# A change to a kernel

A Trainium2 kernel in Tile for eight cores. Each change is traced through the code before it is run; then its result is given, and at the end why.

## The inputs

From the reference program:

~~~python
kernel_name = 'mk_adj_resnorm_d2_adj_64_15752b'
def setup_float32(seed: int = 0):
    np.random.seed(seed)
    _w = jnp.asarray
    def _rec_inputs():
        import jax
        import jax.numpy as jnp
        _gk = jax.random.key(0)
        x = -0.0005207 + 1.001 * jax.random.normal(jax.random.fold_in(_gk, 1), (16, 1024, 64), jnp.float32)
        _w = (1.0 + jnp.arange(1024, dtype=jnp.float32)) ** -0.5
        _w = _w / _w.mean()
        _pij = jnp.clip(0.015625 * _w[:, None] * _w[None, :], 0.0, 1.0)
        _a = jax.random.uniform(jax.random.fold_in(_gk, 2), (1024, 1024)) < _pij
        _a = jnp.logical_or(_a, jnp.swapaxes(_a, -1, -2))
        _a = jnp.logical_or(_a, jnp.eye(1024, dtype=bool))
        _af = _a.astype(jnp.float32)
        _af = _af * jax.random.uniform(jax.random.fold_in(_gk, 3), (1024, 1024), jnp.float32, 0.05, 1)
        adj = _af
        return x, adj
    x, adj = _rec_inputs()
    def _L0_gnn_setup():
        import jax, jax.numpy as jnp
        import numpy as np
        B, N, C_IN, C_OUT = (16, 2048, 64, 64)
        key = jax.random.key(0)
        ks = jax.random.split(key, 7)
        scale = 1.0 / np.sqrt(C_IN)
        return {'x': jax.random.normal(ks[0], (B, N, C_IN), dtype=jnp.float32), 'adj': jax.random.uniform(ks[1], (N, N), dtype=jnp.float32), 'Wq': jax.random.normal(ks[2], (C_OUT, C_IN), dtype=jnp.float32) * scale, 'bq': jax.random.normal(ks[3], (C_OUT,), dtype=jnp.float32) * scale, 'Wk': jax.random.normal(ks[4], (C_OUT, C_IN), dtype=jnp.float32) * scale, 'bk': jax.random.normal(ks[5], (C_OUT,), dtype=jnp.float32) * scale, 'Wv': jax.random.normal(ks[6], (C_OUT, C_IN), dtype=jnp.float32) * scale}
    _L0_gnn_all = _L0_gnn_setup()
    _L0_gnn_in = {k: v for k, v in _L0_gnn_all.items() if k in ('Wq', 'bq', 'Wk', 'bk', 'Wv', )}
    del _L0_gnn_all
    def _L1_gnn_setup():
        import jax, jax.numpy as jnp
        import numpy as np
        B, N, IN_SIZE, K, OUT = (32, 2048, 64, 2, 64)
        NUM_MATRICES = 2 * K + 1
        key = jax.random.key(0)
        k1, k2, k3, k4 = jax.random.split(key, 4)
        inputs_and_state = jax.random.normal(k1, (B, N, IN_SIZE), dtype=jnp.float32)
        support0 = jax.random.uniform(k2, (N, N), dtype=jnp.float32) / N
        support1 = jax.random.uniform(k3, (N, N), dtype=jnp.float32) / N
        fan_in, fan_out = (IN_SIZE * NUM_MATRICES, OUT)
        std = 1.414 * np.sqrt(2.0 / (fan_in + fan_out))
        weight = jax.random.normal(k4, (fan_in, fan_out), dtype=jnp.float32) * std
        bias = jnp.zeros((OUT,), dtype=jnp.float32)
        return {'inputs_and_state': inputs_and_state, 'support0': support0, 'support1': support1, 'weight': weight, 'bias': bias}
    _L1_gnn_all = _L1_gnn_setup()
    _L1_gnn_in = {k: v for k, v in _L1_gnn_all.items() if k in ('weight', 'bias', )}
    del _L1_gnn_all
    return {
        "x": x,
        "adj": adj,
        "L0_gnn_Wq": _L0_gnn_in["Wq"],
        "L0_gnn_bq": _L0_gnn_in["bq"],
        "L0_gnn_Wk": _L0_gnn_in["Wk"],
        "L0_gnn_bk": _L0_gnn_in["bk"],
        "L0_gnn_Wv": _L0_gnn_in["Wv"],
        "L1_gnn_weight": _L1_gnn_in["weight"],
        "L1_gnn_bias": _L1_gnn_in["bias"],
    }
def setup_inputs():
    return {k: jnp.asarray(v).astype(jnp.bfloat16) for k, v in setup_float32(0).items()}
~~~

## The kernel

This version passes the check below.

~~~python
from concourse import mybir
import concourse.bass as bass
from concourse.libnrt import CoreAddress, get_dma_mask_from_physical, logical_to_physical_core_id
from concourse.masks import make_identity
F32 = mybir.dt.float32
BF = mybir.dt.bfloat16
ACT = mybir.ActivationFunctionType
ALU = mybir.AluOpType
AX = mybir.AxisListType
GROUPS = (range(1, 4), range(4, 8))
def input_shard_spec():
    return {"x": (("core_a", "core_b", "hbm"), None, None)}
def kernel(tc, ins, outs):
    nc = tc.nc
    E = mybir.EngineType
    with (
        tc.tile_pool(name="const", bufs=1) as cp,
        tc.tile_pool(name="data", bufs=1) as dp,
        tc.tile_pool(name="small", bufs=2) as sp,
        tc.tile_pool(name="psM", bufs=1, space=bass.MemoryType.PSUM) as psM,
    ):
        adjT = [dp.tile([128, 8, 4, 128], BF, name=f"adjT{half}") for half in range(2)]
        every = [dp.tile([128, len(GROUPS[k % 2]), 256], BF, name=f"every{k}") for k in range(8)]
        with (
            tc.collective(replica_groups=[list(range(8))], shared_outs=[adjT[0][:], adjT[1][:], *(e[:] for e in every)], sems=11) as cc,
            tc.manual_schedule(engines={E.PE, E.DVE, E.Activation, E.Pool}),
        ):
            body(tc, ins, outs, cc, cp, dp, sp, psM, adjT, every)
def body(tc, ins, outs, cc, cp, dp, sp, psM, adjT, every):
    nc = tc.nc
    x, adj = ins["x"], ins["adj"]
    wq, wk, bk, wv = (ins["L0_gnn_" + k] for k in ("Wq", "Wk", "bk", "Wv"))
    w1, b1 = ins["L1_gnn_weight"], ins["L1_gnn_bias"]
    out = outs[0]
    ident = cp.tile([128, 128], BF, name="ident")
    make_identity(nc, ident[:])
    x_sb = dp.tile([128, 2, 8, 64], BF, name="x_sb")
    wqk = cp.tile([64, 3, 64], BF, name="wqk")
    bk_sb = cp.tile([64, 1], BF, name="bk_sb")
    w1_sb = cp.tile([128, 5, 64], BF, name="w1_sb")
    bias_bc = cp.tile([128, 64], BF, name="bias_bc")
    adj_sb = dp.tile([128, 1024], BF, name="adj_sb")
    xv = x.rearrange("b (p t) c -> p b t c", t=8)
    nc.sync.dma_start(out=x_sb[:, 0], in_=xv[:, 0])
    nc.scalar.dma_start(out=wqk[:, 0, :], in_=wq[:, :])
    nc.scalar.dma_start(out=wqk[:, 1, :], in_=wk[:, :])
    nc.scalar.dma_start(out=bk_sb[:, 0:1], in_=bk[:].rearrange("(p f) -> p f", f=1))
    pid = nc.sync.partition_id()
    nc.sync.dma_start(out=adj_sb[:], in_=adj.rearrange("(p t) m -> p t m", t=8)[:, bass.ds(pid, 1), :].rearrange("p t m -> p (t m)"))
    nc.sync.dma_start(out=x_sb[:, 1], in_=xv[:, 1])
    nc.sync.dma_start(out=wqk[:, 2, :], in_=wv[:, :])
    nc.scalar.preload_act_table_set("natural_log_exp_and_others")
    w1v = w1.rearrange("(k c) o -> c k o", c=64)
    nc.gpsimd.dma_start(out=w1_sb[0:64], in_=w1v)
    nc.gpsimd.dma_start(out=w1_sb[64:128], in_=w1v)
    nc.gpsimd.dma_start(out=bias_bc[:], in_=b1[:].rearrange("(f c) -> f c", f=1).broadcast_to([128, 64]))
    xz = [[dp.tile([128, 512], BF, name=f"xz{b}{h}") for h in range(2)] for b in range(2)]
    for b in range(2):
        for h in range(2):
            nc.gpsimd.memset(xz[b][h][64 - 64 * h : 128 - 64 * h, :], 0.0)
    warm = cp.tile([128, 512], BF, name="warm")
    nc.vector.memset(warm[:], 0.0)
    cen = cp.tile([128, 128], BF, name="cen")
    nc.vector.memset(cen[:], 0.0)
    nc.vector.memset(cen[0:64, 0:64], -1.0 / 64)
    nc.vector.memset(cen[64:128, 64:128], -1.0 / 64)
    ones2 = cp.tile([128, 128], BF, name="ones2")
    nc.vector.memset(ones2[:], 0.0)
    nc.vector.memset(ones2[0:64, 0:64], 1.0 / 64)
    nc.vector.memset(ones2[64:128, 64:128], 1.0 / 64)
    onesblk = cp.tile([128, 2], BF, name="onesblk")
    nc.vector.memset(onesblk[:], 0.0)
    nc.vector.memset(onesblk[0:64, 0:1], 1.0 / 64)
    nc.vector.memset(onesblk[64:128, 1:2], 1.0 / 64)
    eps = cp.tile([128, 1], F32, name="eps")
    nc.vector.memset(eps[:], 1e-5)
    wvblk = cp.tile([128, 128], BF, name="wvblk")
    nc.vector.memset(wvblk[:], 0.0)
    w3blk = cp.tile([128, 3, 128], BF, name="w3blk")
    nc.vector.memset(w3blk[:], 0.0)
    nc.vector.tensor_add(cen[:], cen[:], ident[:])
    at = cp.tile([128, 128], BF, name="at")
    dvec = cp.tile([128, 1], F32, name="dvec")
    xt = [dp.tile([128, 512], BF, name=f"xt{b}") for b in range(2)]
    gt = [dp.tile([128, 1024], BF, name=f"gt{b}") for b in range(2)]
    v_sb = dp.tile([128, 8, 2, 64], BF, name="v_sb")
    negm = cp.tile([128, 16], F32, name="negm")
    ssum = cp.tile([128, 16], F32, name="ssum")
    rsum = cp.tile([128, 16], F32, name="rsum")
    Ex = dp.tile([128, 16, 1024], BF, name="Ex")
    us = dp.tile([128, 16, 64], BF, name="us")
    u_sb = dp.tile([128, 2, 8, 64], F32, name="u_sb")
    slot = dp.tile([128, 2, 512], BF, name="slot")
    P = {}
    def bank(tag, dtype=F32, shape=(128, 512)):
        return psM.tile(list(shape), dtype, name=tag)
    def transpose_x(b, pst):
        P["xt"] = pst
        for i in range(4):
            nc.tensor.transpose(pst[:, i, :], x_sb[:, b, 2 * i : 2 * i + 2, :].rearrange("p h c -> p (h c)"), ident[:])
    def xt_out(b):
        nc.vector.tensor_copy(xt[b][:], P["xt"][:].rearrange("a t p -> a (t p)"))
        for h in range(2):
            nc.gpsimd.tensor_copy(xz[b][h][64 * h : 64 * h + 64, :], xt[b][64 * h : 64 * h + 64, :])
    def g_mm(b, h, psg):
        P["g", h] = psg
        nc.tensor.matmul(psg[:], lhsT=at[64 * h : 64 * h + 64, :], rhs=xt[b][64 * h : 64 * h + 64, :], start=True, stop=True)
    def g_out_act(b, h, lo, hi):
        nc.scalar.activation(gt[b][:, 512 * h + lo : 512 * h + hi], P["g", h][:, lo:hi], ACT.Identity, bias=dvec[:, 0:1])
    def g_out_dve(b, h, lo, hi):
        nc.vector.tensor_scalar(gt[b][:, 512 * h + lo : 512 * h + hi], P["g", h][:, lo:hi], dvec[:, 0:1], None, op0=ALU.add)
    def v_mm(b, tag):
        psv = P["v"] = bank(tag)
        for i in range(4):
            nc.tensor.matmul(psv[:, 128 * i : 128 * i + 128], lhsT=xt[b][:, 128 * i : 128 * i + 128], rhs=wvblk[:], start=True, stop=True, skip_group_check=True)
    def v_out(b):
        nc.scalar.copy(v_sb[:, :, b], P["v"][:].rearrange("p (t c) -> p t c", c=64))
    S = {}
    def heat(ps, n):
        nc.tensor.matmul(ps[:, 0:n], lhsT=warm[:, 0:128], rhs=warm[:, 0:n], start=True, stop=True)
    def s_mm(k, hot=0):
        b, t = divmod(k, 8)
        S[k] = ps = psS.tile([128, 1024], F32, name="S")
        col = 512 * (t % 2) + 128 * (t // 2)
        if hot:
            heat(ps, hot)
        for h in range(2):
            hs = slice(64 * h, 64 * h + 64) if k < 2 else slice(0, 128)
            nc.tensor.matmul(ps[:, 512 * h : 512 * h + 512], lhsT=gt[b][hs, col : col + 128], rhs=xz[b][h][:] if k > 1 else xt[b][hs, :], start=True, stop=True)
    def s_max(k):
        nc.vector.tensor_reduce(negm[:, k : k + 1], S[k][:], axis=AX.X, op=ALU.max, negate=True)
    def s_exp(k):
        nc.scalar.activation(Ex[:, k, :], S[k][:], ACT.Exp, bias=negm[:, k : k + 1], accum_out=ssum[:, k : k + 1])
    with tc.tile_pool(name="ps0", bufs=1, space=bass.MemoryType.PSUM) as ps0:
        t0 = [ps0.tile([128, 4, 128], BF, name="b0"), *(ps0.tile([128, 512], F32, name=f"b{k}") for k in range(1, 6))]
        for _ in range(5):
            heat(t0[3], 512)
        transpose_x(0, t0[0])
        xt_out(0)
        psw = t0[1]
        heat(t0[3], 256)
        for h in range(2):
            hs = slice(64 * h, 64 * h + 64)
            nc.tensor.matmul(psw[hs, 0:128], lhsT=wqk[:, 1], rhs=wqk[:, 0].unsqueeze(1).broadcast_to([64, 2, 64]), start=True, stop=True, skip_group_check=True)
        nc.vector.tensor_copy(at[:], psw[:, 0:128])
        heat(t0[3], 512)
        g_mm(0, 0, t0[4])
        g_mm(0, 1, t0[5])
        for h in range(2):
            hs = slice(64 * h, 64 * h + 64)
            nc.tensor.matmul(psw[hs, 192:193], lhsT=wqk[:, 0], rhs=bk_sb[:], start=True, stop=True, skip_group_check=True)
        nc.vector.tensor_copy(dvec[:], psw[:, 192:193])
        g_out_dve(0, 0, 0, 256)
        g_out_act(0, 1, 0, 256)
        g_out_dve(0, 0, 256, 512)
        def adj_block(half):
            pt = bank(("mm", "acc")[half], BF, (128, 4, 128))
            for t in range(4):
                nc.tensor.transpose(pt[:, t, :], adj_sb[:, 4 * half + t :: 8], ident[:])
            nc.scalar.copy(slot[:, half], pt[:].rearrange("m t n -> m (t n)"))
            if half == 0:
                g_out_act(0, 1, 256, 512)
            inc = cc.remote_dma_broadcast_einops(adjT[half][:].rearrange("m r t n -> m r (t n)"), slot[:, half], remote_sem=cc.sems[half], local_sem=cc.sems[10], repeat="R p f -> S p R f")
            cc.wait_inc(cc.sems[half], inc, acquire=[adjT[half][:]])
        adj_block(0)
        for h in range(2):
            hs = slice(64 * h, 64 * h + 64)
            nc.tensor.matmul(t0[2][hs, 0:64], lhsT=wqk[:, 2], rhs=cen[0:64, 0:64], start=True, stop=True, skip_group_check=True)
        for h in range(2):
            hs = slice(64 * h, 64 * h + 64)
            nc.scalar.copy(wvblk[hs, hs], t0[2][hs, 0:64])
    psS_cm = tc.tile_pool(name="psS", bufs=3, space=bass.MemoryType.PSUM, reuse_waits="tile")
    psS = psS_cm.__enter__()
    s_mm(0)
    s_max(0)
    adj_block(1)
    s_mm(1, 512)
    s_exp(0)
    transpose_x(1, bank("mm", BF, (128, 4, 128)))
    s_mm(2, 512)
    w3 = cp.tile([128, 4, 64], F32, name="w3")
    bias_c = cp.tile([128, 64], BF, name="bias_c")
    def w3_prep():
        w24 = cp.tile([128, 64], F32, name="w24")
        nc.gpsimd.tensor_add(w24[:], w1_sb[:, 2], w1_sb[:, 4])
        nc.gpsimd.tensor_add(w3[:, 0], w24[:], w24[:])
        nc.gpsimd.tensor_add(w3[:, 1], w1_sb[:, 1], w1_sb[:, 3])
        nc.gpsimd.tensor_sub(w3[:, 2], w1_sb[:, 0], w24[:])
        for h in range(2):
            hs = slice(64 * h, 64 * h + 64)
            nc.gpsimd.tensor_add(w3[hs, 2], w3[hs, 2], ident[hs, hs])
        nc.gpsimd.tensor_copy(w3[:, 3], bias_bc[:])
        fold = cp.tile([128, 4, 32], F32, name="fold")
        nc.gpsimd.tensor_add(fold[:], w3[:, :, 0:32], w3[:, :, 32:64])
        for n in (16, 8, 4, 2, 1):
            nc.gpsimd.tensor_add(fold[:, :, 0:n], fold[:, :, 0:n], fold[:, :, n : 2 * n])
        w3m = cp.tile([128, 4], F32, name="w3m")
        nc.gpsimd.tensor_scalar(w3m[:], fold[:, :, 0], 1.0 / 64, None, op0=ALU.mult)
        for k in range(3):
            for h in range(2):
                hs = slice(64 * h, 64 * h + 64)
                nc.gpsimd.tensor_scalar(w3blk[hs, k, hs], w3[hs, k], w3m[hs, k : k + 1], None, op0=ALU.subtract)
        nc.gpsimd.tensor_scalar(bias_c[:], w3[:, 3], w3m[:, 3:4], None, op0=ALU.subtract)
    ob = [dp.tile([128, 8, 64], BF, name=f"o{b}") for b in range(2)]
    biasb = bias_c[:].unsqueeze(1).broadcast_to([128, 8, 64])
    biasb4 = bias_c[:].unsqueeze(1).broadcast_to([128, 4, 64])
    def w3_mm(dst, lhs, k, start):
        for i in range(4):
            nc.tensor.matmul(dst[:, 128 * i : 128 * i + 128], lhsT=lhs[:, 128 * i : 128 * i + 128], rhs=w3blk[:, k], start=start and i == 0, stop=False, skip_group_check=True)
    def a_blk(tn, tm):
        return adjT[tm // 4][:, tn, tm % 4, :]
    def u_mm(b, half, tag, tns=range(8)):
        if half == 0 and tag:
            P["u", b] = bank(tag)
        for tn in tns:
            for tm in range(4 * half, 4 * half + 4):
                nc.tensor.matmul(P["u", b][:, 64 * tn : 64 * tn + 64], lhsT=a_blk(tn, tm), rhs=v_sb[:, tm, b], start=tn == tns[0] and tm == 0, stop=tm == 7, skip_group_check=True)
    def u_out(b, lo=0, hi=8):
        nc.scalar.copy(u_sb[:, b, lo:hi].rearrange("p t c -> p (t c)"), P["u", b][:, 64 * lo : 64 * hi])
    def recip(lo, hi):
        nc.vector.reciprocal(rsum[:, lo:hi], ssum[:, lo:hi])
    def us_pool(k):
        nc.gpsimd.tensor_scalar(us[:, k], u_sb[:, k // 8, k % 8], rsum[:, k : k + 1], None, op0=ALU.mult)
    def hop(dst, rhs, tms, tns, start):
        for k, tn in enumerate(tns):
            for tm in tms:
                nc.tensor.matmul(dst[:, 64 * k : 64 * k + 64], lhsT=a_blk(tn, tm), rhs=rhs[:, tm], start=start and k == 0 and tm == 0, stop=tm == 7, skip_group_check=True)
    def ln2(b, pv, lo, hi):
        n = hi - lo
        sq2 = sp.tile([128, n, 64], F32, name=f"sq2_{n}")
        ss = sp.tile([128, n], F32, name=f"ss_{n}")
        l2 = sp.tile([128, n], F32, name=f"l2_{n}")
        rs2 = sp.tile([128, n], F32, name=f"rs2_{n}")
        pv = pv.rearrange("p (t c) -> p t c", c=64)
        nc.scalar.activation(sq2[:], pv, ACT.Square)
        yield
        nc.vector.tensor_reduce(ss[:], sq2[:], axis=AX.X, op=ALU.add)
        nc.scalar.activation(l2[:], ss[:], ACT.Ln, bias=eps[:, 0:1], scale=1.0 / 64)
        nc.scalar.activation(rs2[:], l2[:], ACT.Exp, scale=-0.5)
        yield
        nc.vector.tensor_tensor(ob[b][:, lo:hi], pv, rs2[:].unsqueeze(2).broadcast_to([128, n, 64]), op=ALU.mult)
        send(b, lo, hi)
        yield
    ov = out.rearrange("(r b) (p t) c -> b p r (t c)", b=2, t=8)
    def send(b, lo, hi):
        piece = 2 * (2 * b + lo // 4)
        for arm in tc.SwitchCoreId(engines=[mybir.EngineType.Pool], n=128):
            base, rank = arm.logical - arm.logical % 8, arm.logical % 8
            phys = [logical_to_physical_core_id(base + r) for r in range(8)]
            masks = [get_dma_mask_from_physical(phys[r], phys[0]) for r in range(8)]
            to = CoreAddress.from_physical(phys[0])
            for k, ranks in enumerate(GROUPS):
                land, sem = every[piece + k], cc.sems[2 + piece + k]
                if rank in ranks:
                    cc.remote_dma(land[:, rank - ranks[0]], ob[b][:, lo:hi].rearrange("p t c -> p (t c)"), remote_sem=sem, pid=to.pnc, routing_id=to.rid, dma_engine_mask=masks[rank])
                elif rank == 0:
                    cc.wait_inc(sem, sum(masks[r].bit_count() for r in ranks), acquire=[land[:]])
    sq0 = dp.tile([128, 512], BF, name="sq0")
    yc0 = dp.tile([128, 512], BF, name="yc0")
    yn0 = dp.tile([128, 512], BF, name="yn0")
    lnv = dp.tile([128, 2, 8], F32, name="lnv")
    rstd = dp.tile([128, 2, 8], F32, name="rstd")
    zr = dp.tile([128, 2, 8, 64], F32, name="zr")
    z2 = dp.tile([128, 2, 8, 64], BF, name="z2")
    z1 = dp.tile([128, 2, 8, 64], F32, name="z1")
    zs = dp.tile([128, 2, 8, 64], F32, name="zs")
    z0 = dp.tile([128, 2, 8, 64], BF, name="z0")
    a1 = dp.tile([128, 2, 8, 64], BF, name="a1")
    def grp(ap):
        return ap.rearrange("p (t c) -> p t c", c=64)
    def av_nat(dst, ks, first, last):
        for k in ks:
            for t in range(8):
                lo = 512 * (t % 2) + 128 * (t // 2)
                nc.tensor.matmul(dst[:, 64 * t : 64 * t + 64], lhsT=Ex[:, k, lo : lo + 128], rhs=us[:, k], start=k == first and t == 0, stop=k == last, skip_group_check=True)
    def av0_nat(lo, hi, last):
        if lo == 0:
            P["nat0"] = bank("mm")
        av_nat(P["nat0"], range(lo, hi), 0, last)
    def yn0_out():
        nc.scalar.copy(yn0[:], P["nat0"][:])
    def av0_t(lo, hi):
        for k in range(lo, hi):
            for h in range(2):
                nc.tensor.matmul(P["acc0"][64 * h : 64 * h + 64, :], lhsT=us[:, k], rhs=Ex[:, k, 512 * h : 512 * h + 512], start=False, stop=k == 7, skip_group_check=True)
    def cen0():
        P["acc0"] = bank("acc")
        nc.tensor.matmul(P["acc0"][:], lhsT=cen[:], rhs=xt[0][:], start=True, stop=False, skip_group_check=True)
    def tr0():
        for i in range(4):
            nc.tensor.matmul(P["acc0"][:, 128 * i : 128 * i + 128], lhsT=yn0[:, 128 * i : 128 * i + 128], rhs=ident[:], start=False, stop=False, skip_group_check=True)
    def yc0_out():
        nc.vector.tensor_copy(yc0[:], P["acc0"][:])
    def sq0_out():
        nc.scalar.activation(sq0[:], P["acc0"][:], ACT.Square)
    def psv0_mm():
        P["psv0"] = bank("acc")
        for i in range(4):
            nc.tensor.matmul(P["psv0"][:, 2 * i : 2 * i + 2], lhsT=sq0[:, 128 * i : 128 * i + 128], rhs=onesblk[:], start=True, stop=True, skip_group_check=True)
    def pz0_mm(k):
        P["pz", k] = bank(("mm", "acc", "acc")[k])
        w3_mm(P["pz", k], yc0, k, True)
    def rstd_act(b, ps):
        nc.scalar.activation(lnv[:, b], ps[:, 0:8], ACT.Ln, bias=eps[:, 0:1])
        nc.scalar.activation(rstd[:, b], lnv[:, b], ACT.Exp, scale=-0.5)
    def z_out(b, dst, src, lo, hi):
        nc.vector.tensor_tensor(dst[:, b, lo:hi], grp(src[:])[:, lo:hi], rstd[:, b, lo:hi].unsqueeze(2).broadcast_to([128, hi - lo, 64]), op=ALU.mult)
    def z0_pool(dst, k):
        nc.scalar.copy(zr[:, k - 1].rearrange("p t c -> p (t c)"), P["pz", k][:])
        nc.gpsimd.tensor_tensor(dst[:, 0] if k == 1 else zr[:, 1], zr[:, k - 1], rstd[:, 0].unsqueeze(2).broadcast_to([128, 8, 64]), op=ALU.mult)
        if k == 2:
            nc.gpsimd.tensor_tensor(dst[:, 0], zr[:, 1], biasb, op=ALU.add)
    def hop1_0(tns):
        if tns[0] == 0:
            P["pa0"] = bank("mm")
        hop(P["pa0"][:, 64 * tns[0] : 64 * tns[-1] + 64], z2[:, 0], range(8), tns, tns[0] == 0)
    def a0_out():
        nc.vector.tensor_tensor(a1[:, 0], grp(P["pa0"][:]), z1[:, 0], op=ALU.add)
    def y0_mm(g, tns, first=False, last=False):
        if first:
            P["y0", g] = bank(("mm", "acc")[g])
        for tn in tns:
            hop(P["y0", g][:, 64 * tn - 256 * g : 64 * tn - 256 * g + 64], a1[:, 0], range(8), [tn], tn % 4 == 0)
        if last:
            nc.tensor.matmul(P["y0", g][:, 0:256], lhsT=ident[:], rhs=z0[:, 0, 4 * g : 4 * g + 4], start=False, stop=True, skip_group_check=True)
    def nop():
        pass
    def us_pools(lo, hi):
        for k in range(lo, hi):
            us_pool(k)
    def us_dve(k):
        nc.vector.tensor_scalar(us[:, k], u_sb[:, k // 8, k % 8], rsum[:, k : k + 1], None, op0=ALU.mult)
    lo4, hi4 = range(4), range(4, 8)
    fill = [
        (lambda: v_mm(0, "acc"), lambda: v_out(0), lambda: xt_out(1), nop),
        (lambda: (g_mm(1, 0, bank("mm")), g_mm(1, 1, bank("acc"))), lambda: g_out_act(1, 1, 0, 512), lambda: g_out_dve(1, 0, 0, 512), nop),
        (lambda: (u_mm(0, 0, "mm"), v_mm(1, "acc")), nop, nop, nop),
        (lambda: u_mm(0, 1, "mm"), lambda: v_out(1), nop, nop),
        (lambda: u_mm(1, 0, "acc", lo4), lambda: u_out(0), lambda: (recip(0, 4), us_pools(0, 4)), nop),
        (lambda: (u_mm(1, 1, "acc", lo4), av0_nat(0, 2, 4)), nop, lambda: (recip(4, 5), us_pools(4, 5), w3_prep()), nop),
        (lambda: av0_nat(2, 5, 4), lambda: u_out(1, 0, 4), lambda: (recip(5, 6), us_dve(5)), nop),
        (lambda: (cen0(), av0_t(5, 6)), yn0_out, lambda: (recip(6, 8), us_dve(6), us_dve(7)), nop),
        (lambda: (tr0(), av0_t(6, 8), s_mm(10)), nop, yc0_out, nop),
        (
            lambda: (u_mm(1, 0, "mm", hi4), u_mm(1, 1, None, hi4)),
            lambda: (sq0_out(), u_out(1, 4, 8), psv0_mm(), pz0_mm(0), rstd_act(0, P["psv0"])),
            nop,
            nop,
        ),
        (lambda: pz0_mm(1), nop, lambda: (z_out(0, z2, P["pz", 0], 0, 8), recip(8, 10), us_pools(8, 10)), nop),
        (lambda: hop1_0(range(0, 2)), lambda: z0_pool(z1, 1), lambda: (recip(10, 11), us_pools(10, 11)), nop),
        (lambda: hop1_0(range(2, 5)), nop, lambda: (recip(11, 12), us_pools(11, 12)), nop),
        (lambda: hop1_0(range(5, 8)), nop, lambda: (recip(12, 13), us_pools(12, 13)), nop),
        (nop, nop, lambda: (recip(13, 14), us_dve(13)), nop),
        (nop, nop, nop, nop),
    ]
    HOT = {}
    for k in range(16):
        pe, act0, dve, act1 = fill[k]
        pe()
        act0()
        if k + 3 < 16 and k + 3 != 10:
            s_mm(k + 3, HOT.get(k + 3, 0))
        if k + 1 < 16:
            s_max(k + 1)
        dve()
        if k + 1 < 16:
            s_exp(k + 1)
        act1()
    psS_cm.__exit__(None, None, None)
    with tc.tile_pool(name="psT", bufs=1, space=bass.MemoryType.PSUM, reuse_waits="tile") as psT:
        T = [psT.tile([128, 512], F32, name=f"t{k}") for k in range(6)]
        nat, acc1 = T[4], [T[2], T[3]]
        psv, pz2, pz1, pz0 = T[4], T[0], T[1], T[5]
        pa = acc1
        py = [T[1], T[5], T[4], T[0]]
        def av1(k):
            for q in range(2):
                for h in range(2):
                    nc.tensor.matmul(acc1[q][64 * h : 64 * h + 64, 0:256], lhsT=us[:, k], rhs=Ex[:, k, 512 * h + 256 * q : 512 * h + 256 * q + 256], start=False, stop=k == 15, skip_group_check=True)
        yn = dp.tile([128, 512], BF, name="yn")
        av_nat(nat, range(8, 14), 8, 13)
        for q in range(2):
            nc.tensor.matmul(acc1[q][:, 0:256], lhsT=cen[:], rhs=xt[1][:, 256 * q : 256 * q + 256], start=True, stop=False, skip_group_check=True)
        pz0_mm(2)
        recip(14, 15)
        us_dve(14)
        a0_out()
        av1(14)
        nc.scalar.copy(yn[:], nat[:])
        z0_pool(z0, 2)
        cc.wait_inc(cc.sems[10], 2 * nc.gpsimd.remote_dma_broadcast_local_sem_inc, acquire_for_writing=[slot[:]], block_collective=True)
        recip(15, 16)
        us_dve(15)
        for q in range(2):
            for i in range(2):
                nc.tensor.matmul(acc1[q][:, 128 * i : 128 * i + 128], lhsT=yn[:, 256 * q + 128 * i : 256 * q + 128 * i + 128], rhs=ident[:], start=False, stop=False, skip_group_check=True)
        av1(15)
        y0_mm(0, range(0, 3), first=True)
        yc = dp.tile([128, 2, 256], BF, name="yc")
        sq = dp.tile([128, 2, 256], BF, name="sq")
        for q in range(2):
            nc.vector.tensor_copy(yc[:, 1 - q], acc1[1 - q][:, 0:256])
            nc.scalar.activation(sq[:, q], acc1[q][:, 0:256], ACT.Square)
        for i in range(4):
            nc.tensor.matmul(psv[:, 2 * i : 2 * i + 2], lhsT=sq[:, i // 2, 128 * (i % 2) : 128 * (i % 2) + 128], rhs=onesblk[:], start=True, stop=True, skip_group_check=True)
        ycf = yc[:].rearrange("p q n -> p (q n)")
        w3_mm(pz2, ycf, 0, True)
        rstd_act(1, psv)
        y0_mm(0, range(3, 4))
        w3_mm(pz1, ycf, 1, True)
        w3_mm(pz0, ycf, 2, True)
        y0_mm(0, (), last=True)
        l0 = [ln2(0, P["y0", 0][:, 0:256], 0, 4)]
        z_out(1, z2, pz2, 0, 4)
        z_out(1, z2, pz2, 4, 8)
        next(l0[0])
        y0_mm(1, hi4, first=True, last=True)
        l0.append(ln2(0, P["y0", 1][:, 0:256], 4, 8))
        hop(pa[0], z2[:, 1], lo4, lo4, True)
        hop(pa[1], z2[:, 1], lo4, hi4, True)
        next(l0[0])
        z_out(1, z1, pz1, 0, 8)
        hop(pa[0], z2[:, 1], hi4, lo4, False)
        next(l0[0])
        z_out(1, zs, pz0, 0, 8)
        nc.gpsimd.tensor_tensor(z0[:, 1], zs[:, 1], biasb, op=ALU.add)
        next(l0[1])
        next(l0[1])
        def a1_out(g):
            nc.vector.tensor_tensor(a1[:, 1, 4 * g : 4 * g + 4], grp(pa[g][:, 0:256]), z1[:, 1, 4 * g : 4 * g + 4], op=ALU.add)
        a1_out(0)
        hop(pa[1], z2[:, 1], hi4, hi4, False)
        a1_out(1)
        next(l0[1])
        def y1_mm(g, tms, first=False, last=False):
            hop(py[g], a1[:, 1], tms, range(2 * g, 2 * g + 2), first)
            if last:
                nc.tensor.matmul(py[g][:, 0:128], lhsT=ident[:], rhs=z0[:, 1, 2 * g : 2 * g + 2], start=False, stop=True, skip_group_check=True)
        def ln2_pair(lo, split):
            pd, pa_ = py[lo // 2], py[lo // 2 + 1]
            ss = sp.tile([128, 4], F32, name="ss_p")
            l2 = sp.tile([128, 4], F32, name="l2_p")
            rs2 = sp.tile([128, 4], F32, name="rs2_p")
            sqa = sp.tile([128, 2, 64], F32, name="sqa")
            sqd = sp.tile([128, 2, 64], F32, name="sqd")
            nc.scalar.activation(sqd[:], grp(pd[:, 0:128]), ACT.Square)
            for j in range(2):
                nc.scalar.activation(sqa[:, j], pa_[:, 64 * j : 64 * j + 64], ACT.Square, accum_out=ss[:, 2 + j : 3 + j])
            yield
            nc.vector.tensor_reduce(ss[:, 0:2], sqd[:], axis=AX.X, op=ALU.add)
            nc.scalar.activation(l2[:], ss[:], ACT.Ln, bias=eps[:, 0:1], scale=1.0 / 64)
            nc.scalar.activation(rs2[:], l2[:], ACT.Exp, scale=-0.5)
            yield
            for j, ps in ((0, pd), (2, pa_))[0 : 1 if split else 2]:
                nc.vector.tensor_tensor(ob[1][:, lo + j : lo + j + 2], grp(ps[:, 0:128]), rs2[:, j : j + 2].unsqueeze(2).broadcast_to([128, 2, 64]), op=ALU.mult)
            for j in (2, 3) if split else ():
                nc.scalar.activation(ob[1][:, lo + j], pa_[:, 64 * j - 128 : 64 * j - 64], ACT.Copy, scale=rs2[:, j : j + 1])
            send(1, lo, lo + 4)
            yield
        for tms, first in ((lo4, True), (hi4, False)):
            for g in range(2):
                y1_mm(g, tms, first, not first)
        l1 = [ln2_pair(0, False), ln2_pair(4, True)]
        next(l1[0])
        next(l1[0])
        for g in range(2, 4):
            y1_mm(g, range(8), True, True)
        next(l1[0])
        next(l1[1])
        next(l1[1])
        next(l1[1])
    for arm in tc.SwitchCoreId(engines=[mybir.EngineType.SP], n=128):
        if arm.logical % 8 == 0:
            for piece in range(4):
                b, lo = divmod(4 * piece, 8)
                cols = slice(64 * lo, 64 * lo + 256)
                nc.sync.dma_start(out=ov[b][:, 0:1, cols], in_=ob[b][:, lo : lo + 4].rearrange("p t c -> p (t c)").unsqueeze(1))
                for k, ranks in enumerate(GROUPS):
                    nc.sync.dma_start(out=ov[b][:, ranks[0] : ranks[-1] + 1, cols], in_=every[2 * piece + k][:])
~~~

## The check

Each version is built for the chip and then run in the instruction-level simulator with its race detector on. The run must end, and the outputs must be finite and agree with the reference within bounds. A version can fail by a data race, a semaphore race, a deadlock, NaN or inf, wrong values, a read of memory that it has not written, or a refusal by the build. The simulator fills memory that was never written with NaN and refuses most reads of bytes that still belong to an earlier tile. Tile gives a tile its slot at its first write; tiles of one tag take their slots in the order in which the code first writes them, while other ready work may be reordered; a deadlock over slots is found when the kernel is built.

## Change 1, to the kernel above

~~~diff
--- before.py
+++ after.py
@@ -180,6 +180,7 @@
     s_mm(2, 512)
     w3 = cp.tile([128, 4, 64], F32, name="w3")
     bias_c = cp.tile([128, 64], BF, name="bias_c")
+    w3m = cp.tile([128, 4], F32, name="w3m")
     def w3_prep():
         w24 = cp.tile([128, 64], F32, name="w24")
         nc.gpsimd.tensor_add(w24[:], w1_sb[:, 2], w1_sb[:, 4])
@@ -194,8 +195,8 @@
         nc.gpsimd.tensor_add(fold[:], w3[:, :, 0:32], w3[:, :, 32:64])
         for n in (16, 8, 4, 2, 1):
             nc.gpsimd.tensor_add(fold[:, :, 0:n], fold[:, :, 0:n], fold[:, :, n : 2 * n])
-        w3m = cp.tile([128, 4], F32, name="w3m")
         nc.gpsimd.tensor_scalar(w3m[:], fold[:, :, 0], 1.0 / 64, None, op0=ALU.mult)
+    def w3_centre():
         for k in range(3):
             for h in range(2):
                 hs = slice(64 * h, 64 * h + 64)
@@ -333,24 +334,24 @@
     lo4, hi4 = range(4), range(4, 8)
     fill = [
         (lambda: v_mm(0, "acc"), lambda: v_out(0), lambda: xt_out(1), nop),
-        (lambda: (g_mm(1, 0, bank("mm")), g_mm(1, 1, bank("acc"))), lambda: g_out_act(1, 1, 0, 512), lambda: g_out_dve(1, 0, 0, 512), nop),
+        (lambda: (g_mm(1, 0, bank("mm")), g_mm(1, 1, bank("acc"))), lambda: g_out_act(1, 1, 0, 512), lambda: (g_out_dve(1, 0, 0, 512), w3_prep()), nop),
         (lambda: (u_mm(0, 0, "mm"), v_mm(1, "acc")), nop, nop, nop),
         (lambda: u_mm(0, 1, "mm"), lambda: v_out(1), nop, nop),
         (lambda: u_mm(1, 0, "acc", lo4), lambda: u_out(0), lambda: (recip(0, 4), us_pools(0, 4)), nop),
-        (lambda: (u_mm(1, 1, "acc", lo4), av0_nat(0, 2, 4)), nop, lambda: (recip(4, 5), us_pools(4, 5), w3_prep()), nop),
+        (lambda: (u_mm(1, 1, "acc", lo4), av0_nat(0, 2, 4)), nop, lambda: (recip(4, 5), us_pools(4, 5), w3_centre()), nop),
         (lambda: av0_nat(2, 5, 4), lambda: u_out(1, 0, 4), lambda: (recip(5, 6), us_dve(5)), nop),
-        (lambda: (cen0(), av0_t(5, 6)), yn0_out, lambda: (recip(6, 8), us_dve(6), us_dve(7)), nop),
-        (lambda: (tr0(), av0_t(6, 8), s_mm(10)), nop, yc0_out, nop),
+        (lambda: (cen0(), av0_t(5, 6)), yn0_out, lambda: (recip(6, 7), us_dve(6)), nop),
+        (lambda: (tr0(), av0_t(6, 8)), nop, lambda: (recip(7, 8), us_dve(7)), nop),
+        (lambda: u_mm(1, 0, "mm", hi4), lambda: (sq0_out(), psv0_mm(), u_mm(1, 1, None, hi4)), yc0_out, nop),
         (
-            lambda: (u_mm(1, 0, "mm", hi4), u_mm(1, 1, None, hi4)),
-            lambda: (sq0_out(), u_out(1, 4, 8), psv0_mm(), pz0_mm(0), rstd_act(0, P["psv0"])),
             nop,
+            lambda: (u_out(1, 4, 8), pz0_mm(0), rstd_act(0, P["psv0"]), pz0_mm(1)),
+            lambda: (recip(8, 10), us_pools(8, 10)),
             nop,
         ),
-        (lambda: pz0_mm(1), nop, lambda: (z_out(0, z2, P["pz", 0], 0, 8), recip(8, 10), us_pools(8, 10)), nop),
-        (lambda: hop1_0(range(0, 2)), lambda: z0_pool(z1, 1), lambda: (recip(10, 11), us_pools(10, 11)), nop),
-        (lambda: hop1_0(range(2, 5)), nop, lambda: (recip(11, 12), us_pools(11, 12)), nop),
-        (lambda: hop1_0(range(5, 8)), nop, lambda: (recip(12, 13), us_pools(12, 13)), nop),
+        (nop, nop, lambda: (z_out(0, z2, P["pz", 0], 0, 8), recip(10, 11), us_pools(10, 11)), nop),
+        (lambda: hop1_0(range(0, 3)), lambda: z0_pool(z1, 1), lambda: (recip(11, 12), us_pools(11, 12)), nop),
+        (lambda: hop1_0(range(3, 8)), nop, lambda: (recip(12, 13), us_pools(12, 13)), nop),
         (nop, nop, lambda: (recip(13, 14), us_dve(13)), nop),
         (nop, nop, nop, nop),
     ]
@@ -359,7 +360,7 @@
         pe, act0, dve, act1 = fill[k]
         pe()
         act0()
-        if k + 3 < 16 and k + 3 != 10:
+        if k + 3 < 16:
             s_mm(k + 3, HOT.get(k + 3, 0))
         if k + 1 < 16:
             s_max(k + 1)
~~~

### Trace

1. The diff, hunk by hunk.
 - Hunk 1 creates `w3m` (tag "w3m", pool `const`, [128, 4] F32) outside `w3_prep`.
 - Hunk 2 removes the inner `w3m` and splits the tail, which writes `w3blk` and `bias_c`, into `w3_centre`.
 - Hunk 3 rewrites `fill`:
   - `w3_prep` goes to entry 1 and `w3_centre` to entry 5.
   - Entry 7 loses `us_dve(7)` and narrows `recip(6, 8)` to `recip(6, 7)`. Entry 8 gains `recip(7, 8), us_dve(7)` and loses `s_mm(10)` and `yc0_out`.
   - Entry 9 holds `u_mm(1, 0, "mm", hi4)`, `sq0_out`, `psv0_mm`, `u_mm(1, 1, None, hi4)` and `yc0_out`.
   - Entry 10 holds `u_out(1, 4, 8)`, `pz0_mm(0)`, `rstd_act`, `pz0_mm(1)` and the reciprocals for 8 and 9.
   - Later hops and scalings move. The PSUM tags touched are "mm", "acc" and "S".
 - Hunk 4 drops the exception `k + 3 != 10`, so the loop issues `s_mm(10)`.

2. Is the `w3m` move sound? `nc.gpsimd.tensor_scalar(w3m[:], fold[:, :, 0], ...)` stays in `w3_prep`, called at k=1. The readers are in `w3_centre`, called at k=5. The name now lives in `body`, so the closure finds it. Both run on Pool, and Tile tracks the read after write. `w3` is likewise defined outside and written at k=1. The inputs `w1_sb`, `bias_bc` and `ident` were loaded or built at the top. `w3blk` is first read by `w3_mm` through `pz0_mm(0)` at k=10, and `bias_c` later still, so each has its writer first. All operands are in SBUF, which Pool may use.

3. Does `fill` still hold 16 entries of four? Entries 0 to 8 are one-liners, entry 9 is the new one-liner, and entry 10 is the multi-line tuple. That tuple reads `nop`, the `u_out` lambda, the `recip(8, 10)` lambda, `nop`. Entries 11, 12, 13, 14 and 15 follow. The count is 16, and `pe, act0, dve, act1 = fill[k]` unpacks every one.

4. Is `s_mm(10)` issued once, and does its slot come free? The loop at k=7 calls `s_mm(10)`, and entry 8 no longer does. Tag "S" has bufs=3, so S[10] takes the slot of S[7], whose last reader is `s_exp(7)`, written at k=6. First trip: k=0 issues `s_mm(3)`, which takes the slot of S[0], and `s_exp(0)` precedes the loop. Last: `s_mm(15)` at k=12 follows `s_exp(12)` at k=11. The slots come free in order.

5. Each trip runs `pe()`, `act0()`, `s_mm(k+3)`, `s_max(k+1)`, `dve()`, `s_exp(k+1)`. So everything in `pe` of entry k is written before anything in `dve` of entry k. Each reader of `us` must therefore find its writer in an earlier entry.
 - k=5 `av0_nat(0, 2, 4)` reads us[0] and us[1]. They are written by `us_pools(0, 4)` at k=4.
 - k=6 `av0_nat(2, 5, 4)` reads us[2], us[3] and us[4]. The last is written by `us_pools(4, 5)` at k=5.
 - k=7 `av0_t(5, 6)` reads us[5], written by `us_dve(5)` at k=6.
 - k=8 `av0_t(6, 8)` runs `for k in range(6, 8)`, so it reads us[6] and us[7]. us[6] comes from `us_dve(6)` at k=7.

6. Who writes us[7] before that read? Entry 7's `dve` is now `(recip(6, 7), us_dve(6))`. Entry 8's `pe` is `(tr0(), av0_t(6, 8))`, and entry 8's `dve` is `(recip(7, 8), us_dve(7))`. At k=8 the matmul `lhsT=us[:, k]` with k=7 is written in `pe()`, and `nc.vector.tensor_scalar(us[:, k], ...)` for k=7 comes afterwards in `dve()`. No other line writes us[:, 7]: `us_pools(0, 4)` covers 0 to 3, `us_pools(4, 5)` covers 4, and the later calls cover 8 and up. No memset touches `us`. Tag "us" is in pool `data` with bufs=1, and no earlier tile there gave the slot data.

7. Could the tracker turn the order round? It derives dependencies from the order of the code: a read traced first and a write traced second is a write after read. `us_dve(7)` then waits for the matmul, not the reverse. The two accesses are ordered, so this is no race, but the matmul meets bytes never written. Both its passes (h=0 and h=1) use that operand.

8. What follows from those bytes? The simulator fills them with NaN, and the matmul would put NaN into all of `P["acc0"]`, then `yc0`, `z2` and batch 0's outputs. The read itself comes before any such value in an output.

9. Remaining place: does the "acc" bank deadlock at k=9? `psv0_mm()` calls `bank("acc")` before `yc0_out`, the last reader of acc0. PE's first write to `psv0` must wait for `yc0_out` on DVE. Before that, DVE has `us_dve(7)`, waiting on the earlier `av0_t`, and `s_max(10)`, waiting on `s_mm(10)` from k=7, ahead of `psv0_mm` on PE. Of PE's work, `yc0_out` needs only matmuls of k=7 and k=8. No DVE instruction before it waits on PE work behind `psv0_mm`, so there is no cycle. `sq0_out` and `yc0_out` read one bank on two engines, a pairing the Trainium skill's PSUM page says collides; Tile orders same-bank pairs.

10. Remaining moves at k=10 to 13.
 - `u_out(1, 4, 8)` reads the "mm" tile filled at k=9, before `pz0_mm(0)` takes "mm".
 - `pz0_mm(1)` takes "acc" after `rstd_act` has read `psv0`.
 - `z_out` at k=11 reads pz 0 and writes `z2`. `hop1_0(range(0, 3))` at k=12 then takes "mm" and reads `z2`.
 - `z0_pool(z1, 1)` at k=12 reads pz 1 in "acc" before any later owner.
 - `us_pools(12, 13)` at k=13 reads u_sb t=4, written at k=10, and `recip(12, 13)` before it reads ssum[12], from `s_exp(12)` at k=11.
 These hold.

11. Weighing. The one fault is certain on every schedule: at k=8 `av0_t(6, 8)` reads us[:, 7] before `us_dve(7)`, which the change moved into the later `dve` of the same trip. NaN in an output would be the consequence and is ranked behind the read. The forecast is a failure by a read of unwritten memory.

Verdict before the run: it reads memory that it has not written, or goes out of bounds (chance of passing: 3 in 100).

### Result

The version read memory that it had not written, or went out of bounds.

~~~text
concourse.bass_interp.WorkerFailure: Worker process crashed during simulation: 1 (exit code 1), 2 (exit code 1), 3 (exit code 1), 4 (exit code 1), 5 (exit code 1), 6 (exit code 1), 7 (exit code 1), 8 (exit code 1)
Worker 1 raised RuntimeError: Attempt to read data for sbuf tensor us_185 (id: 45) accessed memory that's uninitialized
(The other workers' errors are in this exception's `raised`, and on stderr.)
~~~

## Trying a fix

Step 6 found it: `us_185` is tile `us`, and the uninitialized part is us[:, 7]. A repair must put the read after `us_dve(7)`. Moving only the seventh `av0_t` pass to entry 9's `pe` keeps the later scaling and still precedes `sq0_out` and `yc0_out`.

~~~diff
--- before.py
+++ after.py
@@ -342,6 +342,6 @@
         (lambda: av0_nat(2, 5, 4), lambda: u_out(1, 0, 4), lambda: (recip(5, 6), us_dve(5)), nop),
         (lambda: (cen0(), av0_t(5, 6)), yn0_out, lambda: (recip(6, 7), us_dve(6)), nop),
-        (lambda: (tr0(), av0_t(6, 8)), nop, lambda: (recip(7, 8), us_dve(7)), nop),
-        (lambda: u_mm(1, 0, "mm", hi4), lambda: (sq0_out(), psv0_mm(), u_mm(1, 1, None, hi4)), yc0_out, nop),
+        (lambda: (tr0(), av0_t(6, 7)), nop, lambda: (recip(7, 8), us_dve(7)), nop),
+        (lambda: (av0_t(7, 8), u_mm(1, 0, "mm", hi4)), lambda: (sq0_out(), psv0_mm(), u_mm(1, 1, None, hi4)), yc0_out, nop),
         (
             nop,
~~~

Entry 8's `dve` writes us[:, 7] before entry 9's `pe` reads it, and both readers of acc0 follow that matmul. The accumulation keeps its single start in `cen0`. The remaining risk is that `psv0_mm` claims "acc" before `yc0_out` is written. `yc0_out` waits only on `s_mm(10)`, `av0_t(7, 8)` and `sq0_out`, all free of `psv0_mm`, so no cycle forms. A pass is likely. Chance of passing: 88 in 100.

The patched version passed the check.

The run confirms that `us` is now read only after it is written, and that the build finds no deadlock; a chip run was not made. The patch cures the fault and takes back none of the moves. It gives up `av0_t(7, 8)` ahead of `s_mm(11)`; `sq0_out` now waits for a matmul of trip 9. Two wordings are off. "the seventh `av0_t` pass" is the one for k=7, the third of three. "waits only on" is too narrow: `s_max(9)` and `us_dve(7)` also precede `yc0_out` on DVE.

## Why change 1 failed

Code order decides the case: Tile makes a write traced after a read wait for that read, so a producer placed later in code cannot feed an earlier consumer. In the starting kernel `recip(6, 8), us_dve(6), us_dve(7)` stood in entry 7's `dve`, ahead of entry 8's `pe`.

A chip would be harmed too: by code order the matmuls take whatever bytes SBUF holds there into `acc0`, hence batch 0's result (not run).

The trace in hindsight. The forecast was right. Steps 5 and 6 decided it, and they hold. The message confirms the tensor.

Step 9 names only some of the DVE instructions that precede `yc0_out`: at k=8 `s_max(9)` also stands there, waiting on `s_mm(9)` from k=6. Its finding of no cycle is unchanged. The patched version keeps `yc0_out` after `psv0_mm` in entry 9, and it builds and runs through. There `yc0_out` also needs the matmuls of `av0_t(7, 8)` in trip 9, which stand ahead of `psv0_mm` on PE. The pass also agrees with the moves checked in steps 2, 4 and 10, though no run tested them one by one. No step rested on left-out lines.

To carry over. When a scaling or other producer is moved between entries of a phased schedule, check for each index the consumer reads that its writer comes earlier in the order in which the loop calls the phases, including within one entry.
